# A change to a kernel

A Trainium2 kernel in raw Bass. Each change is traced through the code before it is run; then its result is given, and at the end why.

## The inputs

The reference program's inputs, by name, type and shape:

~~~text
x: float32 [12500, 128]
src: int32 [200000]
dst: int32 [200000]
edge_attr_4: float32 [200000, 4]
edge_weight: float32 [200000]
node_vec1: float32 [12500, 1]
L0_gnn_sc_ws: float32 [32, 32]
L0_gnn_sc_wv: float32 [32, 32]
L0_gnn_lin1_ws: float32 [32, 32]
L0_gnn_lin1_wv: float32 [32, 32]
L0_gnn_fc_w1: float32 [8, 64]
L0_gnn_fc_w2: float32 [64, 64]
L0_gnn_fc_w3: float32 [64, 128]
L0_gnn_lin2_ws: float32 [64, 32]
L0_gnn_lin2_wv: float32 [64, 32]
L0_gnn_alpha_w: float32 [64, 1]
~~~

## The kernel

This version passes the check below. Parts that the changes do not touch are left out, as marked.

~~~python
from contextlib import ExitStack
from dataclasses import dataclass
import numpy as np
import concourse.bass as bass
from concourse import mybir
F32 = mybir.dt.float32
I32 = mybir.dt.int32
ALU = mybir.AluOpType
ACT = mybir.ActivationFunctionType
AX_X = mybir.AxisListType.X
P = 128
NODES, DIM = 12500, 128
EDGES = 200000
MUL, RBF, HID = 32, 8, 64
CUTOFF = 6.0
EPS = 1e-5
TILES = 6
GROUP = TILES * P
SLOTS = 4
QUAD = SLOTS * GROUP
ITERS = EDGES // QUAD
assert EDGES - ITERS * QUAD <= GROUP
SEGS = 16
SEG = QUAD // SEGS
UNIT = 2 * SEG
UNITS = QUAD // (2 * UNIT)
EDGES_PAD = (ITERS + 2) * QUAD
GROUPS = (ITERS + 1) * SLOTS
OFFSET = [u * GROUP for u in range(SLOTS)]
PAIRS = TILES // 2
META = 5 * TILES
HALVES = 2
NEAR = P // HALVES
HALF_GROUP = GROUP // HALVES
# ... lines 35 to 40 stand in the diff
REST = NBLK - STEPS * NB
REST_ROWS = [min(P, NODES - (STEPS * NB + j) * P) for j in range(REST)]
MSG = 8 * MUL
assert REST == 2 and NB == 4
assert STEPS % RING == 0 and (ITERS - 2 - STEPS) % RING == 0 and NB == 2 * REST
COUNT, COLS = MSG, MSG + 1
ALPHA, L2 = 0, 1 + DIM
EARLY = 22
EARLY0 = 42
PLAIN = EARLY0 - 3 - STEPS
TAIL = NBLK - EARLY * NB
PAIR = 2
assert EARLY0 % RING == 0 and PLAIN % RING == 0 and (EARLY - 1) % RING == 0
assert EARLY0 + EARLY == ITERS - 1 and TAIL == 2 * NB + REST
LAST_ROWS = 112
assert PAIRS * LAST_ROWS >= EDGES - ITERS * QUAD and EDGES - ITERS * QUAD <= HALF_GROUP
WINDOW_STEPS = (9, 14, 19)
WIDEST_STEP = 20
SPAN = 4 * CUTOFF
TINY = 2e-5 / SPAN
FAR = 65536.0 / SPAN
ROUND = 1.5 * 2 ** 23
TURN = float(np.nextafter(np.float32(2 * np.pi), np.float32(0)))
@dataclass(frozen=True)
class Turn:
    i: object
    phase: int
    full: object
    def ahead(self, k):
        steps = self.phase + k
        return Turn(self.i + k, steps % RING, self.full + steps // RING)
def turn_of(i):
    return Turn(i, i % RING, i // RING)
def turn_in(t, first, k):
    start = turn_of(first)
    return Turn(RING * t + first, start.phase, t + start.full).ahead(k)
def at_least(eng, sem, value):
    if not isinstance(value, int) or value > 0:
        eng.wait_ge(sem, value)
def gnn_kernel(nc, x, src, dst, sh, dist, node_vec, sc_ws, sc_wv, lin1_ws, lin1_wv,
               fc_w1, fc_w2, fc_w3, lin2_ws, lin2_wv, alpha_w, out):
    lin_table = nc.dram_tensor("lin_table", [NODES, DIM], F32, kind="Internal").ap()
    near_table = nc.dram_tensor("near_table", [GROUPS * P], F32, kind="Internal").ap()
    skip_table = nc.dram_tensor("skip_table", [NODES, DIM], F32, kind="Internal").ap()
    key_table = nc.dram_tensor("key_table", [GROUPS * GROUP], F32, kind="Internal").ap()
    def node_rows(table, step):
        return table[bass.ds(step * (NB * P), NB * P), :].rearrange("(b p) d -> p b d", p=P)
    def rest_rows(table, j):
        lo = (STEPS * NB + j) * P
        return table[lo:lo + REST_ROWS[j], :]
    def group_blocks():
        return [(b, min(P, GROUPS - b * P)) for b in range(-(-GROUPS // P))]
    GB = len(group_blocks())
    def padded(b):
        return (b * P + group_blocks()[b][1]) * GROUP > EDGES
    def window_steps(b):
        return sum(8 if padded(k) else 7 for k in range(b))
    def blocks(n):
        return NB if n < STEPS else REST
    def edges(i):
        return bass.ds(i * QUAD, QUAD)
    def src_rows(i):
        return src[edges(i)].rearrange("(u h p j) -> p (u h) j", u=SLOTS, h=HALVES, j=PAIRS)
    def by_halves(ap):
        return ap.rearrange("p u (h j) -> p (u h) j", h=HALVES)
    with ExitStack() as top:
        def sb(name, shape, dt=F32, ctx=top):
            return ctx.enter_context(nc.sbuf_tensor(name, shape, dt))
        agg = sb("agg", [P, (NBLK + 1) * COLS])
        ident = sb("ident", [P, P])
        iota1 = sb("iota1", [P, P])
        w1 = sb("w1", [P, SEGS // 2, P])
        w2 = sb("w2", [P, P])
        w3 = sb("w3", [P, 2, P])
        w_sc = sb("w_sc", [P, DIM])
        w_lin2 = sb("w_lin2", [P, 2, L2])
        row_scale = sb("row_scale", [P, NBLK])
        minus_mean = sb("minus_mean", [P, NBLK])
        per_turn = sb("per_turn", [P, 1])
        attr_lin2 = sb("attr_lin2", [P, NBLK])
# ... lines 121 to 134 left out
        src_ix = sb("src_ix", [P, RING, SLOTS, TILES], I32)
# ... lines 136 to 138 left out
        with ExitStack() as st:
            def s1(name, shape, dt=F32):
                return sb(name, shape, dt, st)
            def sem(name):
                return st.enter_context(nc.semaphore(name))
# ... lines 144 to 212 left out
            with nc.Block() as block:
                @block.sync
                def _(sp):
# ... lines 216 to 227 left out
                    def weights():
# ... lines 229 to 231 left out
                        for half in range(2):
                            rows = slice(half * HID, (half + 1) * HID)
                            yield w2[rows, rows], fc_w2
                            yield w3[rows, half, :], fc_w3
# ... lines 236 to 274 left out
                def _(pool):
# ... lines 276 to 300 left out
                def _(act):
# ... lines 302 to 341 left out
                def _(pe):
# ... lines 343 to 381 left out
                def _(dve):
# ... lines 383 to 431 left out
                    def places():
# ... lines 433 to 454 left out
                        first, steps = EARLY0 * SLOTS, EARLY * SLOTS
                        dve.scalar_tensor_tensor(out=short_of[:, 0:steps].rearrange("p (n u) -> p n u", u=SLOTS),
                                                 in0=iota1[0:1, 0:EARLY].unsqueeze(2).to_broadcast([1, EARLY, SLOTS]), scalar=float(NB),
                                                 in1=blk_f[:, first:first + steps].rearrange("p (n u) -> p n u", u=SLOTS),
                                                 op0=ALU.mult, op1=ALU.subtract).then_inc(turns_step, 1)
                        dve.tensor_scalar(short_of[:, steps:], blk_f[:, first + steps:], -1.0, float(EARLY * NB), ALU.mult, ALU.add).then_inc(turns_step, 1)
# ... lines 461 to 470 left out
                    for w in (w_lin1, w_sc_m, w1, w2, w_lin2_m, w3):
# ... lines 472 to 517 left out
                    dve.tensor_scalar(w3[:], w3[:], float(HID ** -0.5), None, ALU.mult).then_inc(const_step, 1)
        passes = nc.values_load(passes_i[0:1, 0:1], min_val=1, max_val=-(-NODES // NEAR) * NBLK + 1)
        with ExitStack() as st:
# ... lines 521 to 529 left out
            harm = s2("harm", [P, RING, SLOTS, 4 * TILES])
            key_of = s2("key_of", [P, RING, SLOTS, TILES])
            near_at_node = s2("near_at_node", [P, RING, SLOTS])
            lin_g = s2("lin_g", [P, SLOTS * TILES, DIM])
# ... lines 534 to 552 left out
            onehot = s2("onehot", [P, SLOTS, TILES, NEAR])
            lin_sh = s2("lin_sh", [P, TILES, 3, MUL])
            dot = s2("dot", [P, 2, TILES, MUL])
            lin_sh0 = s2("lin_sh0", [P, 2, TILES, DIM])
            w_s = s2("w_s", [P, TILES, MUL])
            msg = s2("msg", [P, 2, TILES, MSG + 1])
# ... lines 559 to 570 left out
            ps_w = st.enter_context(nc.psum_tensor("ps_w", [P, 8 * P], F32))
# ... lines 572 to 600 left out
            h1_done, h1_ready, h2_done, h2_ready = sem("h1_done"), sem("h1_ready"), sem("h2_done"), sem("h2_ready")
            w_ready, w_copied, w_read = sem("w_ready"), sem("w_copied"), sem("w_read")
            msg_ready, sums_ready = sem("msg_ready"), sem("sums_ready")
# ... lines 604 to 612 left out
            def w_part(u, i):
                return w_sb[:, u % 2, :].rearrange("p (t w c) -> p t w c", t=TILES, c=MUL)[:, :, i, :]
            def held(i):
                return slice(0, TILES, HALVES) if isinstance(i, int) and i == ITERS else slice(0, TILES)
            def landed(s, u):
                if isinstance(s.i, int) and s.i == ITERS:
                    return 16 * (TILES * ITERS + PAIRS)
                return 16 * (TILES * RING * s.full + TILES * (s.phase + 1))
            def wait_rows(eng, s, u):
                eng.wait_ge(gathered[u], landed(s, u))
            def slot_tiles(s, u):
                return lin_g[:, u * TILES:(u + 1) * TILES]
# ... lines 625 to 630 left out
            def ps_key(u):
                return ps_slot(u)[:, 4 * TILES:]
            def harm_col(t):
                return 4 * (t % HALVES * PAIRS + t // HALVES)
            def sh_vec(u):
                in_psum = ps_slot(u)[:, 0:4 * TILES].rearrange("p (t m) -> p t m", m=4)
                return in_psum[:, :, 1:4].unsqueeze(3).to_broadcast([P, TILES, 3, MUL])
# ... lines 638 to 658 left out
            def spread_m(ap):
                return ap.unsqueeze(2).to_broadcast([P, TILES, 3, MUL])
            assert [s.num for s in sems] == list(range(sems[0].num, sems[0].num + len(sems)))
            with nc.Fori(0, passes):
                nc.sync.sem_clear(range(sems[0].num, sems[0].num + len(sems)))
                nc.all_engine_barrier()
                with nc.Block() as block:
                    @block.sync
                    def _(sp):
# ... lines 668 to 672 left out
                        def load_key(s):
                            sp.dma_start(key_of[:, s.phase], key_table[edges(s.i)].rearrange("(u p t) -> p u t", u=SLOTS, t=TILES)).then_inc(key_in[s.phase], 16)
# ... lines 675 to 700 left out
                        load_dist(turn_of(0))
                        load_rest()
                        load_harm(turn_of(0))
                        load_src(turn_of(1))
                        def store_keys(b):
                            n = group_blocks()[b][1]
                            sp.wait_ge(near_step, NEAR_STEPS[b])
                            sp.dma_start(near_table[b * P * P:(b * P + n) * P].rearrange("(g e) -> g e", e=P), near_key[0:n, b, :]).then_inc(near_out, 16)
                            sp.wait_ge(key_step, KEY_STEPS * (b + 1))
                            sp.dma_start(key_table[b * P * GROUP:(b * P + n) * GROUP].rearrange("(g e) -> g e", e=GROUP),
                                         key_all[0:n, b % 2, :]).then_inc(key_out[b], 16)
                        store_keys(0)
                        sp.wait_ge(near_out, 16)
                        sp.wait_ge(key_out[0], 16)
                        load_key(turn_of(0))
                        load_near(turn_of(0))
                        load_dist(turn_of(1))
                        for b in range(1, GB):
                            store_keys(b)
                        sp.wait_ge(near_out, 16 * GB)
                        for b in range(1, GB):
                            sp.wait_ge(key_out[b], 16)
                        load_key(turn_of(1))
                        load_near(turn_of(1))
                        load_harm(turn_of(1))
                        load_dist(turn_of(2))
                        def body(s, share=False, early=False, store=False):
                            if share and not isinstance(s.i, int):
                                sp.wait_ge(rows_stored, REST_X + 16 * (s.i - 1))
                                load_step(s.i - 1)
                            if early:
                                load_early(s)
                            at_least(sp, msg_ready, s.i * SLOTS)
                            load_src(s.ahead(2))
                            sp.wait_ge(quot_ready, s.i + 1)
                            load_dist(s.ahead(3))
                            load_harm(s.ahead(2))
                            load_key(s.ahead(2))
                            load_near(s.ahead(2))
                            if share:
                                store_skip(s.i)
                            if store:
                                store_early(s.ahead(-1))
                        body(turn_of(0), share=True)
                        with sp.Fori(0, STEPS // RING) as t:
                            for k in range(RING):
                                body(turn_in(t, 1, k), share=True)
                        with sp.Fori(0, PLAIN // RING) as t:
                            for k in range(RING):
                                body(turn_in(t, 1 + STEPS, k))
                        for i in range(1 + STEPS + PLAIN, EARLY0):
                            body(turn_of(i))
                        body(turn_of(EARLY0), early=True)
                        with sp.Fori(0, (EARLY - 1) // RING) as t:
                            for k in range(RING):
                                body(turn_in(t, EARLY0 + 1, k), early=True, store=True)
                        store_early(turn_of(EARLY0 + EARLY - 1))
                        sp.wait_ge(gathered[0], landed(turn_of(ITERS), 0))
                        sp.wait_ge(gathered[SLOTS - 1], landed(turn_of(ITERS - 1), SLOTS - 1))
                        sp.wait_ge(src_in[0], src_loads(turn_of(RING * (ITERS // RING))))
                        load_src(turn_of(0))
                        for c in range(RING):
                            last = turn_of(ITERS - (ITERS - c) % RING)
                            sp.wait_ge(src_in[c], src_loads(last) + (0 if c else 16))
                            sp.wait_ge(key_in[c], loads(last))
                            sp.wait_ge(harm_in[c], loads(last))
                            sp.wait_ge(near_in[c], loads(last))
                            sp.wait_ge(dist_landed[c], loads(turn_of(ITERS + 1 - (ITERS + 1 - c) % RING)))
                        sp.wait_ge(x_landed, REST_X + 16 * STEPS)
                        for c in range(RING):
                            sp.wait_ge(early_in[c], 16 * len(range(c, EARLY, RING)))
                        sp.wait_ge(rows_stored, SKIP_STORES + 16 * EARLY)
                    @block.gpsimd
                    def _(pool):
                        def gather(s, u, first=False):
                            if not first:
                                if u == 0:
                                    pool.wait_ge(src_in[s.phase], src_loads(s))
                                pool.wait_ge(near_ready, s.i * SLOTS + u - SLOTS + 1)
                                pool.nop(nofuse=True)
# ... lines 781 to 792 stand in the diff
                                    bass.IndirectOffsetOnAxis(ap=src_ix[rows, s.phase, u, col:col + 1], axis=0)).then_inc(gathered[u], 16)
                        for b in range(OB):
                            pool.wait_ge(lin_stored[b], 16 * (len(range(b, STEPS, OB)) + (REST if b == STEPS % OB else 0)))
                        for u in range(SLOTS):
                            gather(turn_of(0), u, first=True)
                        with pool.Fori(0, (ITERS - 2) // RING) as t:
                            for k in range(RING):
                                for u in range(SLOTS):
                                    gather(turn_in(t, 1, k), u)
                        for u in range(SLOTS):
                            gather(turn_of(ITERS - 1), u)
                        gather(turn_of(ITERS), 0)
                        for u in range(SLOTS):
                            pool.wait_ge(gathered[u], landed(turn_of(ITERS if u == 0 else ITERS - 1), u))
                        pool.dma_reset()
                    @block.tensor
                    def _(pe):
                        def layer1(i, k):
                            i, k = i + k // UNITS, k % UNITS
                            if k == 0:
                                pe.wait_ge(rbf_ready, i + 1)
                            at_least(pe, h1_ready, i * UNITS + k)
                            rows = slice(k * 4 * RBF, (k + 1) * 4 * RBF)
                            for part in range(2):
                                mm = pe.matmul(ps_h1[:, part * SEG:(part + 1) * SEG], w1[rows, 2 * k + part, :], rbf[rows, :],
                                               start=True, stop=True)
                            mm.then_inc(h1_done, 1)
                        def layer2(i, k, first=False):
                            i, k = i + k // UNITS, k % UNITS
                            if first:
                                pe.wait_ge(h1_ready, k + 1)
                            at_least(pe, h2_ready, i * UNITS + k)
                            pe.matmul(ps_h2[:, 0:UNIT], w2[:], h1[:, k % 2, :], start=True, stop=True).then_inc(h2_done, 1)
                        def layer3(i, u):
                            i, u = i + u // SLOTS, u % SLOTS
# ... lines 828 to 833 stand in the diff
                            mm.then_inc(w_ready, 1)
                        def near_layer(i, u):
                            n = i * SLOTS + u
                            pe.wait_ge(msg_ready, n + 1)
                            if isinstance(i, int) and i == ITERS:
                                pe.wait_ge(near_copied, n)
                            for j in range(PAIRS):
                                for half in range(1 if isinstance(i, int) and i == ITERS else HALVES):
                                    t = j * HALVES + half
                                    mm = pe.matmul(ps_near[half * NEAR:(half + 1) * NEAR, 0:MSG + 1], onehot[:, u, t, :], msg[:, u % 2, t, :],
                                                   start=(j == 0), stop=(j == PAIRS - 1))
                            mm.then_inc(near_ready, 1)
                        def segment_sum(i, u):
                            n = i * SLOTS + u
                            pe.wait_ge(near_copied, n + 1)
                            if not last_group(i):
                                pe.wait_ge(agg_ready, n + 1)
                            pe.matmul(ps_nodes(i), far_hot[:, u, :], near_sums[:, u % 2, :], start=True, stop=True).then_inc(sums_ready, 1)
                        def turn_early(n, k):
                            if isinstance(n, int) and n == 0 and k == 0:
                                pe.wait_ge(skip_ready, STEPS + 1)
                            else:
                                pe.wait_ge(early_kept, early_pairs(n, k))
                            for b in range(PAIR):
                                for c in range(2):
                                    mm = pe.transpose(ps_skip[:, (2 * b + c) * P:(2 * b + c + 1) * P], early_block(n, PAIR * k + b)[:, c * P:(c + 1) * P], ident[:])
                            mm.then_inc(early_turned, 1)
                        def apply_early(n, k):
                            pe.wait_ge(early_copied, early_pairs(n, k) + 1)
                            for b in range(PAIR):
                                for c in range(2):
                                    mm = pe.matmul(ps_early[:, b, :], sumT[:, (2 * b + c) * P:(2 * b + c + 1) * P], w_lin2[:, c, :], start=(c == 0), stop=(c == 1))
                            mm.then_inc(early_done, 1)
                        def turn_rows(i):
                            pe.wait_ge(centered, i + 1)
                            at_least(pe, skip_ready, i)
                            for b, rows in skip_rows(i):
                                mm = pe.transpose(ps_skip[:, b * P:b * P + rows], rows_in[0:rows, b, :], ident[0:rows, 0:rows])
                            mm.then_inc(rows_turned, 1)
                        def skip_layer(i):
                            pe.wait_ge(hT_ready, i + 1)
                            for b, rows in skip_rows(i):
                                mm = pe.matmul(ps_skip[0:rows, b * P:(b + 1) * P], hT_in[:, b * P:b * P + rows], w_sc[:], start=True, stop=True)
                            mm.then_inc(sc_done, 1)
                        layer1(0, 0)
                        layer1(0, 1)
                        layer2(0, 0, first=True)
                        layer1(0, 2)
                        layer2(0, 1, first=True)
                        layer3(0, 0)
                        def body(i, share=False, early=False, finish=False, last=False):
                            for u in range(SLOTS):
                                if share and u == 1:
                                    turn_rows(i)
                                if not last or u + 3 <= SLOTS:
                                    layer1(i, u + 3)
                                if not last or u + 2 <= SLOTS:
                                    layer2(i, u + 2)
                                layer3(i, u + 1)
                                if u > 0:
                                    segment_sum(i, u - 1)
                                elif not isinstance(i, int) or i > 0:
                                    segment_sum(i - 1, SLOTS - 1)
                                near_layer(i, u)
                                if share and u == 1:
                                    skip_layer(i)
                                if finish and u == 0:
                                    apply_early(i - 1 - EARLY0, 1)
                                if early and u == 1:
                                    turn_early(i - EARLY0, 0)
                                if early and u == 2:
                                    apply_early(i - EARLY0, 0)
                                if early and u == 3:
                                    turn_early(i - EARLY0, 1)
                        body(0, share=True)
                        with pe.Fori(1, STEPS + 1) as i:
                            body(i, share=True)
                        with pe.Fori(STEPS + 1, EARLY0) as i:
                            body(i)
                        for i in range(EARLY0, EARLY0 + EARLY):
                            body(i, early=True, finish=i > EARLY0)
                        body(ITERS - 1, finish=True, last=True)
                        segment_sum(ITERS - 1, SLOTS - 1)
                        near_layer(ITERS, 0)
                        segment_sum(ITERS, 0)
                    @block.scalar
                    def _(act):
                        def distances(s):
                            act.wait_ge(dist_landed[s.phase], loads(s))
                            at_least(act, quot_ready, s.i)
                            act.activation(far[:], dist_in[:, s.phase], ACT.Abs, scale=float(1 / SPAN)).then_inc(far_step, 1)
                        def sines(i):
                            act.wait_ge(frac_ready, i + 1)
                            act.activation(frac[:], frac[:], ACT.Sin, scale=TURN).then_inc(sine_ready, 1)
                            act.wait_ge(sine_ready, i + 1)
                            act.activation(frac[:, 1, :], frac[:, 1, :], ACT.Square).then_inc(square_ready, 1)
                        def silu1(i, k):
                            i, k = i + k // UNITS, k % UNITS
                            act.wait_ge(h1_done, i * UNITS + k + 1)
                            act.activation(h1[:, k % 2, :], ps_h1[:, 0:UNIT], ACT.Silu,
                                           scale=float(RBF ** -0.5)).then_inc(h1_ready, 1)
                        def silu2(i, k):
                            i, k = i + k // UNITS, k % UNITS
                            act.wait_ge(h2_done, i * UNITS + k + 1)
                            act.activation(h2[:, k % 2, :], ps_h2[:, 0:UNIT], ACT.Silu,
                                           scale=float(HID ** -0.5)).then_inc(h2_ready, 1)
                        def scale_lin(s, u):
                            s, u = s.ahead(u // SLOTS), u % SLOTS
                            n = s.i * SLOTS + u
                            wait_rows(act, s, u)
                            if u == 0:
                                act.wait_ge(harm_in[s.phase], loads(s))
                            at_least(act, w_read, n - 1)
                            for j in range(TILES)[held(s.i)]:
                                last = act.activation(lin_sh0[:, u % 2, j, :], slot_tiles(s, u)[:, j, :], ACT.Copy,
                                                      scale=harm[:, s.phase, u, harm_col(j):harm_col(j) + 1])
                            last.then_inc(lin_sh0_ready, 1)
                        def copy_w(i, u):
                            i, u = i + u // SLOTS, u % SLOTS
                            n = i * SLOTS + u
                            act.wait_ge(w_ready, n + 1)
                            at_least(act, w_read, n - 1)
                            act.activation(w_sb[:, u % 2, :], ps_w[:, 0:TILES * P], ACT.Copy).then_inc(w_copied, 1)
                        def copy_near(i, u):
                            n = i * SLOTS + u
                            act.wait_ge(near_ready, n + 1)
                            act.activation(near_sums[:, u % 2, :], ps_near[:, 0:MSG + 1], ACT.Copy).then_inc(near_copied, 1)
                        def center(i):
                            act.wait_ge(x_landed, REST_X + 16 * i)
                            for b, rows in skip_rows(i):
                                last = act.activation(rows_in[0:rows, b, :], x_in[0:rows, b, :], ACT.Relu, bias=minus_mean[0:rows, bass.ds(skip_block(i, b), 1)])
                            last.then_inc(centered, 1)
                        def copy_rows(i):
                            act.wait_ge(rows_turned, i + 1)
                            blk, rows = skip_rows(i)[-1]
                            act.activation(hT_in[:, 0:blk * P + rows], ps_skip[:, 0:blk * P + rows], ACT.Copy).then_inc(hT_ready, 1)
                        def scale_sc(i):
                            act.wait_ge(sc_done, i + 1)
                            for b, rows in skip_rows(i):
                                last = act.activation(ps_skip[0:rows, b * P:(b + 1) * P], ps_skip[0:rows, b * P:(b + 1) * P], ACT.Copy,
                                                      scale=row_scale[0:rows, bass.ds(skip_block(i, b), 1)])
                            last.then_inc(sc_scaled, 1)
# ... lines 976 to 1051 left out
                    def _(dve):
# ... lines 1053 to 1129 left out
                        def products(s, u):
# ... lines 1131 to 1136 left out
                            dve.tensor_copy(ps_slot(u)[:, 0:4 * TILES].rearrange("p (j h m) -> p j h m", j=PAIRS, h=HALVES),
# ... lines 1138 to 1143 left out
                        def columns(s, u):
# ... lines 1145 to 1155 left out
                            dve.tensor_tensor(onehot[:, u, h], iota1[:, 0:NEAR].unsqueeze(1).to_broadcast([P, TILES, NEAR])[:, h],
                                              ps_key(u).unsqueeze(2).to_broadcast([P, TILES, NEAR])[:, h], ALU.is_equal)
# ... lines 1158 to 1213 left out
                        def accumulate(i, u):
# ... lines 1215 to 1217 left out
                            dve.wait_ge(sums_ready, n + 1)
# ... lines 1219 to 1281 left out
        with ExitStack() as st:
            def s3(name, shape, dt=F32):
                return sb(name, shape, dt, st)
            def sem(name):
                return st.enter_context(nc.semaphore(name))
# ... lines 1287 to 1306 left out
            with nc.Block() as block:
                @block.sync
                def _(sp):
# ... lines 1310 to 1320 left out
                def _(pe):
# ... lines 1322 to 1333 left out
                def _(dve):
# ... lines 1335 to 1367 left out
                def _(act):
# ... lines 1369 to 1400 left out
~~~

## The check

Each version is built for the chip and then run in the instruction-level simulator with its race detector on. The run must end, and the outputs must be finite and agree with the reference within bounds. A version can fail by a data race, a semaphore race, a deadlock, NaN or inf, wrong values, a read of memory that it has not written, or a refusal by the build. The simulator fills memory that was never written with NaN and refuses most reads of bytes that still belong to an earlier tile.

## Change 1, to the kernel above

~~~diff
--- before.py
+++ after.py
@@ -35,6 +35,7 @@
 assert HALF_GROUP == UNIT == PAIRS * P
 NO_NODE = 1 << 20
 RING = 3
+WARM = 2
 NBLK = -(-NODES // P)
 NB = 4
 STEPS = NBLK // NB
@@ -781,12 +782,6 @@
                             rows = slice(0, LAST_ROWS if isinstance(s.i, int) and s.i == ITERS else P)
                             tiles = range(TILES)[held(s.i)]
                             for k, t in enumerate(tiles):
-                                if not first and k == 2:
-                                    pool.wait_ge(h2_done, s.i * SLOTS + u)
-                                    pool.nop(nofuse=True)
-                                if not first and k == 4:
-                                    pool.wait_ge(sums_ready, s.i * SLOTS + u - SLOTS + 1)
-                                    pool.nop(nofuse=True)
                                 col = t % HALVES * PAIRS + t // HALVES
                                 pool.indirect_dma_start(
                                     slot_tiles(s, u)[rows, t, :], None, lin_table,
@@ -828,6 +823,8 @@
                             if isinstance(i, int) and (i == ITERS or (i == 0 and u == 0)):
                                 pe.wait_ge(h2_ready, i * UNITS + u + 1)
                             at_least(pe, w_copied, i * SLOTS + u)
+                            for _ in range(WARM):
+                                pe.matmul(ps_w[:, TILES * P:], w2[:], w3[:], start=True, stop=True)
                             cols = h2[:, u % 2, :].rearrange("p (c j) -> p j c", j=PAIRS)
                             for j in range(PAIRS):
                                 mm = pe.matmul(ps_w[:, 2 * j * P:(2 * j + 2) * P], cols[:, j, :], w3[:], start=True, stop=True)
~~~

### Trace

1. Hunks in order.
   - Hunk 1 adds the constant `WARM = 2`.
   - Hunk 2 drops two wait-and-nop pairs from the Pool queue's `gather`: `h2_done` before the tile at k=2 and `sums_ready` before k=4. It touches DMA writes into `lin_g` and reads of `src_ix`, counted by `gathered[u]`.
   - Hunk 3 puts two matmuls into `layer3`, after the `w_copied` wait: output `ps_w[:, 768:1024]`, stationary `w2`, moving `w3`, no semaphore.

2. `WARM` names only the trip count of `for _ in range(WARM)`. No printed name clashes.

3. Does `lin_g` lose its protection against an early overwrite? The kept line is `pool.wait_ge(near_ready, s.i * SLOTS + u - SLOTS + 1)`. With n = 4i+u, the slot was last used by group n-4.
   - i=1, u=0: value 1, so `near_layer(0, 0)` is complete.
   - i=30, u=2: n=122, value 119, so group 118 is complete.
   - Last group: ITERS = 200000//3072 = 65, n=260, value 257, so group 256 is complete.

   `near_layer` for that group runs after `pe.wait_ge(msg_ready, n + 1)`, and its matmuls read all of the group's `msg` tiles. ScalarE's reads are in `scale_lin`, whose last activation increments `lin_sh0_ready`. VectorE's message lines and its wait on that semaphore are left out. The kept wait was already the only one guarding slot reuse ahead of tiles k=0 and k=1, in the same slot and with the same per-slot readers. `scale_lin` signals only after its last tile, so it gives tiles 2 to 5 no separate release point.

4. Did `sums_ready` or `h2_done` guard some other buffer of the gather? `sums_ready` comes from `segment_sum`, which reads `far_hot` and `near_sums`; `h2_done` comes from `layer2`, which reads `w2` and `h1`. The gather touches none of these. Nor does the printed part of `gather` increment either semaphore, so both counts stay whole for `silu2` and `accumulate`.

5. Can increments from two turns now mix on `gathered[u]`? A full turn adds 16*6 = 96. `landed` gives 96 for i=0, 192 for i=1, 6240 for i=64 and 16*(390+3)=6288 for i=65. Gathers of i begin only after `near_ready` for i-1 in that slot, downstream of `wait_rows`, which demands the complete earlier total. The Trainium skill warns that DMAs in flight on one semaphore can fill an intermediate count; here each printed wait is for the full sum, with nothing later in flight.

6. Could `src_ix` be overwritten while gathers use it? SP executes `at_least(sp, msg_ready, s.i * SLOTS)` and then `load_src(s.ahead(2))`, whose phase is that of i-1. Messages for i-1 need its gathered rows, so those DMAs have finished reading indices. The final reload waits on `gathered[0]` and `gathered[3]`.

7. Does faster issue overfill the software descriptor path? The first four gathers issue 24 indirect DMAs with no wait between slots. Later ones remain limited by `near_ready` to four slots of six. The peak does not rise. Dropping waits adds no edge to a cycle, so no deadlock arises here.

8. Warm operands: `w2` is [128,128] and `w3` has 2*128 = 256 columns. The output is 256 fp32 columns, bytes 3072 to 4095 of a 4 KiB tensor, within its second 2 KiB half. This fits the one-bank limit, given that `ps_w` starts on a bank boundary, as the existing 256-column matmuls also suit. `layer2` already consumes all of `w2`, and `layer3` all of `w3`; the setup loop covers both, and `w3[:]` is scaled whole, before the block.

9. Does a warm write collide with ScalarE reading that bank? `copy_w` reads `ps_w[:, 0:768]`, including 512:768 in the same bank. The new lines follow `at_least(pe, w_copied, i * SLOTS + u)`. For n=0 nothing has been copied; n=1 waits for 1; n=122 for 122; n=260 for 260. The next copy waits for `w_ready`, attached to the final real matmul, and the PSUM page of the Trainium skill says matmuls complete in program order. No overlap.

10. Does `start=True` damage an accumulation? It clears the bank's written bits, but j=2 itself starts and stops in 512:768, and j=0, 1 lie in the first half. All outputs are overwritten afterward, with no group left open.

11. Does anything live in `ps_w[:, 768:]`? Printed uses stop at 768. The definitions of `ps_slot` and `ps_nodes` are left out; a hidden alias would bring corruption, but no printed line shows one. Cross-pass reuse is separated by the barrier.

12. The riskiest new access is the warm write beside `copy_w` in one bank, closed by the `w_copied` wait before it and the `w_ready` increment after it. The removed waits appear to be pacing, with slot reuse held by `near_ready`. A pass is forecast, with the hidden PSUM layout as the main doubt.

Verdict before the run: it passes the check (chance of passing: 83 in 100).

### Result

The version passed the check. It also gave the right result on a Trainium2 chip.

## Why change 1 passed

A near version failed with a data race:

~~~text
PsumBankConflict: PSUM bank conflict (core 0): Activation READ(ps_w) and the earlier PE WRITE(ps_w) both use PSUM bank 4, partitions 0-31, and nothing orders them: the earlier instruction is PE instruction #222 and engine Activation is only synchronized with PE instructions through #220.
Prior Instruction I-2317 :  PE Matmult out=[dt.float32@ps_w_set+768:[[1024, 128], [1, 256]]] in=[dt.float32@w3_set:[[256, 128], [1, 256]], dt.float32@w2_set:[[128, 128], [1, 128]]] start_tensor_calc=True stop_tensor_calc=True tile_size=(128, 128) tile_position=(0, 0) 
[cut]
~~~

From that version to this one:

~~~diff
--- before.py
+++ after.py
@@ -36,4 +36,5 @@
 NO_NODE = 1 << 20
 RING = 3
+WARM = 2
 NBLK = -(-NODES // P)
 NB = 4
@@ -823,11 +824,10 @@
                                 pe.wait_ge(h2_ready, i * UNITS + u + 1)
                             at_least(pe, w_copied, i * SLOTS + u)
+                            for _ in range(WARM):
+                                pe.matmul(ps_w[:, TILES * P:], w2[:], w3[:], start=True, stop=True)
                             cols = h2[:, u % 2, :].rearrange("p (c j) -> p j c", j=PAIRS)
                             for j in range(PAIRS):
                                 mm = pe.matmul(ps_w[:, 2 * j * P:(2 * j + 2) * P], cols[:, j, :], w3[:], start=True, stop=True)
                             mm.then_inc(w_ready, 1)
-                        def keep_busy(n):
-                            for _ in range(n):
-                                pe.matmul(ps_w[:, TILES * P:], w2[:], w3[:], start=True, stop=True)
                         def near_layer(i, u):
                             n = i * SLOTS + u
@@ -888,5 +888,4 @@
                                     layer2(i, u + 2)
                                 layer3(i, u + 1)
-                                keep_busy(2)
                                 if u > 0:
                                     segment_sum(i, u - 1)
~~~

The rule comes from the message and the Trainium skill's PSUM page: two engines must not touch one PSUM bank and partition quadrant unordered, even at disjoint columns. Each warm matmul writes `ps_w[:, TILES * P:]`, columns 768:1024, in the same bank as columns 512:768. `copy_w` reads `ps_w[:, 0:TILES * P]` on ScalarE.

Two orders keep it right here. The warm writes follow `at_least(pe, w_copied, i * SLOTS + u)`, so the previous copy has finished. They precede the real matmuls, whose last one carries `mm.then_inc(w_ready, 1)`; the skill states that matmuls complete in program order, so `act.wait_ge(w_ready, n + 1)` covers them too.

In the near version `keep_busy(2)` came after `layer3(i, u + 1)`, hence after the `w_ready` increment. The message shows Activation synchronized with PE only through #220, the earlier write being #222: the synchronized point is exactly two instructions back, which fits the two warm matmuls. Its output, `ps_w_set+768` with 256 columns, identifies that write.

The removed Pool waits did not protect slot reuse: `near_ready` at `s.i * SLOTS + u - SLOTS + 1` still admits a gather only after the slot's previous group is summed. The version also gave the right result on a Trainium2 chip; the near version on a chip is not run.

The trace in hindsight. Step 9 decided it: the warm matmuls sit after the `w_copied` wait and before the increment of `w_ready`. Recounts agree: 65 full turns, group 260 waiting for 257, totals 96, 192, 6240 and 6288, and 24 first DMAs.

Step 3's VectorE part rests on left-out message lines. Step 8 rests on the left-out body of the setup loop for `w2` and `w3`, and on an assumed bank-aligned `ps_w`. Step 11 left open a hidden alias of columns 768:1024; the pass in the simulator and the right result on the chip show no harm from one in those runs.

To carry over. When filler matmuls write spare columns of a PSUM bank that another engine reads, check that they lie after the wait for the previous read and before the matmul whose semaphore releases the next read; disjoint columns are not enough.
